# A change to a kernel

A Trainium2 kernel in raw Bass. Each change is traced through the code before it is run; then its result is given, and at the end why.

## The inputs

From the reference program:

~~~python
kernel_name = 'mk_conv_preact_d2_conv_nhwc256_r2_291665'
_drawn_inputs = setup_inputs
def setup_inputs(seed: int=0):
    np.random.seed(seed)
    _w = jnp.asarray
    def _rec_inputs():
        import jax
        import jax.numpy as jnp
        _gk = jax.random.key(seed)
        x = 7.22e-05 + 1 * jax.random.normal(jax.random.fold_in(_gk, 1), (32, 32, 32, 128), jnp.float32)
        return x
    x = _rec_inputs()
    def _L0_conv_setup():
        import jax, jax.numpy as jnp
        import numpy as np
        B, V, H, CIN, S = (32, 32, 32, 128, 128)
        key = jax.random.key(seed)
        k1, k2 = jax.random.split(key)
        x = jax.random.normal(k1, (B, V, H, CIN), dtype=jnp.float32)
        accumulators = jax.random.uniform(k2, (V, H, CIN, S), dtype=jnp.float32, minval=0.1, maxval=1.1)
        return {'x': x, 'accumulators': accumulators}
    _L0_conv_all = _L0_conv_setup()
    _L0_conv_in = {k: v for k, v in _L0_conv_all.items() if k in ('accumulators',)}
    del _L0_conv_all
    def _L1_conv_setup():
        import jax, jax.numpy as jnp
        import numpy as np
        NEG_SLOPE = 0.01
        LN_EPS = 1e-05
        L2_EPS = 1e-12
        key = jax.random.key(seed)
        ks = jax.random.split(key, 8)
        B, T, N, C = (16, 32, 32, 128)
        local_feat = jax.random.normal(ks[0], (B, T, N, C), dtype=jnp.float32)
        global_feat = jax.random.normal(ks[1], (B, C), dtype=jnp.float32)
        pos = jax.random.normal(ks[2], (B, T * N, 3), dtype=jnp.float32)
        adj_w = jax.random.normal(ks[3], (C, C), dtype=jnp.float32) * (1.0 / np.sqrt(C))
        affine_w = jax.random.normal(ks[4], (C, C), dtype=jnp.float32) * np.sqrt(2.0 / C)
        affine_b = jnp.zeros((C,), dtype=jnp.float32)
        ln_g = jnp.ones((C,), dtype=jnp.float32)
        ln_b = jnp.zeros((C,), dtype=jnp.float32)
        return {'local_feat': local_feat, 'global_feat': global_feat, 'pos': pos, 'adj_w': adj_w, 'affine_w': affine_w, 'affine_b': affine_b, 'ln_g': ln_g, 'ln_b': ln_b}
    _L1_conv_all = _L1_conv_setup()
    _L1_conv_in = {k: v for k, v in _L1_conv_all.items() if k in ('global_feat', 'pos', 'adj_w', 'affine_w', 'affine_b', 'ln_g', 'ln_b')}
    del _L1_conv_all
    return {'x': x, 'L0_conv_accumulators': _L0_conv_in['accumulators'], 'L1_conv_global_feat': _L1_conv_in['global_feat'], 'L1_conv_pos': _L1_conv_in['pos'], 'L1_conv_adj_w': _L1_conv_in['adj_w'], 'L1_conv_affine_w': _L1_conv_in['affine_w'], 'L1_conv_affine_b': _L1_conv_in['affine_b'], 'L1_conv_ln_g': _L1_conv_in['ln_g'], 'L1_conv_ln_b': _L1_conv_in['ln_b']}
def setup_inputs(seed=0):
    import zlib
    import numpy as np
    out = dict(_drawn_inputs(seed))
    spreads = {'L1_conv_affine_b': (0.0, 0.1), 'L1_conv_ln_g': (1.0, 0.2), 'L1_conv_ln_b': (0.0, 0.1)}
    factors = {}
    for name, (base, spread) in spreads.items():
        noise = np.random.default_rng([zlib.crc32(name.encode()), seed]).standard_normal(out[name].shape)
        drawn = base * np.exp(spread * noise) if base else spread * noise
        out[name] = jnp.asarray(drawn.astype(out[name].dtype))
    for name, factor in factors.items():
        out[name] = (out[name] * factor).astype(out[name].dtype)
    return out
~~~

## The kernel

This version passes the check below. Parts that the changes do not touch are left out, as marked.

~~~python
from contextlib import ExitStack
import concourse.bass as bass
import numpy as np
from concourse import mybir
F32 = mybir.dt.float32
F32R = mybir.dt.float32r
I32 = mybir.dt.int32
ALU = mybir.AluOpType
ACT = mybir.ActivationFunctionType
AX = mybir.AxisListType
P = 128
B = 32
NPOS = 1024
C = 128
G = 32
GC = C // G
GN_EPS, LN_EPS, NORM_MIN, SLOPE, SHARP = 1e-5, 1e-5, 1e-12, 0.01, 5.0
LIMIT = 24.0
KAPPA = LN_EPS**0.5
Q = 4
CJ = 4
CP = Q * CJ
NCH = NPOS // CP
# ... lines 24 to 30 left out
NS = 12
BATCHES = ((0, 0, 16), (0, 16, 26), (0, 26, 32), (1, 0, 4), (1, 4, 32))
TT = NPOS // P
HW = NPOS // 2
HT = TT // 2
UN = 2 * TT
RING = 4
LAG = 4
PAIR_ROOM = (5, 1, 2)
PAIRS = len(PAIR_ROOM)
AWAY = 6
BACK = 10
CAST = (3, 7, 11, 14)
QR = NPOS // Q
QH = HW // Q
def casts_before(g):
    return (g // UN) * len(CAST) + sum(k < g % UN for k in CAST)
def build(nc, x, acc, adj_w, aff_w, aff_b, ln_g, ln_b, out, norm_rows, factor_rows):
    ctx = ExitStack()
    with ctx:
        def sem(name):
            return ctx.enter_context(nc.semaphore(name))
        def sb(name, shape, dt=F32, c=ctx):
            return c.enter_context(nc.sbuf_tensor(name, shape, dt))
        X = sb("X", [P, B, NPOS])
        ident = sb("ident", [P, P])
        Ac = sb("Ac", [P, C])
        b1 = sb("b1", [P, C])
        Dm = sb("Dm", [P, 32])
# ... lines 60 to 62 left out
        lbc = sb("lbc", [P, 1])
        gcol = sb("gcol", [P, 1])
        gsum = sb("gsum", [P, B])
        RS = sb("RS", [P, B])
        NB = sb("NB", [P, B])
# ... lines 68 to 70 left out
        same_group = sb("same_group", [P, P], c=l0)
        gvar = sb("gvar", [P, B], c=l0)
        mean = sb("mean", [P, B], c=l0)
        vv = sb("vv", [P, B], c=l0)
        yr = sb("yr", [P, B], c=l0)
        Wt = sb("Wt", [P, WS, CP, C], c=l0)
        LL = sb("LL", [P, 2, 2, CJ * C], c=l0)
# ... lines 78 to 93 left out
        NU = sb("NU", [P, 2, HW], c=l1)
        ZB = sb("ZB", [P, NPOS], c=l1)
        SQ = sb("SQ", [P, NPOS], c=l1)
        nTh = sb("nTh", [P, 2, NPOS], F32R, l1)
        nTl = sb("nTl", [P, 2, NPOS], F32R, l1)
# ... lines 99 to 104 left out
        n2x = sb("n2x", [P, QR], c=l1)
        n2y = sb("n2y", [P, QR], c=l1)
# ... lines 107 to 110 left out
        room = [X[:, B - AWAY + i, :] for i in range(AWAY)]
        ZT = [ZB[:, :], room[0]]
        pairs = [room[i].rearrange("p (t c) -> p t c", t=2) for i in PAIR_ROOM]
        hf = room[3].rearrange("p (e c) -> p e c", e=2)
        qms = [room[4][:, 2 * QH * e:2 * QH * (e + 1)].rearrange("p (t c) -> p t c", t=2) for e in (0, 1)]
        qa = room[4][:, 4 * QH:5 * QH]
        Op, F = OpF[:, 0, :], OpF[:, 1, :]
        ga, gy = SQ[:, 0:HW], SQ[:, HW:2 * HW]
# ... lines 119 to 126 stand in the diff
        W0, W1 = PS[:, 6, :], PS[:, 7, :]
        params_loaded = sem("params_loaded")
# ... lines 129 to 136 left out
        stat_pieces = sem("stat_pieces")
        away_read = sem("away_read")
        stat_steps = sem("stat_steps")
# ... lines 140 to 146 left out
        x_added = sem("x_added")
        spilled = [sem(f"spilled{i}") for i in range(AWAY)]
        returned = sem("returned")
        n2_kept = sem("n2_kept")
        q_kept = sem("q_kept")
        z_ready = sem("z_ready")
        sq_ready = sem("sq_ready")
        n2_made = sem("n2_made")
        n2_clamped = sem("n2_clamped")
# ... lines 156 to 161 stand in the diff
        queries_made = sem("queries_made")
        uTh_ready = sem("uTh_ready")
        uTl_ready = sem("uTl_ready")
        values_made = sem("values_made")
        hf_ready = sem("hf_ready")
# ... lines 167 to 172 left out
        attended = sem("attended")
        output_taken = sem("output_taken")
# ... lines 175 to 178 left out
        output_weighted = sem("output_weighted")
        output_centred = sem("output_centred")
# ... lines 181 to 186 stand in the diff
        g_dve = sem("g_dve")
# ... lines 188 to 193 stand in the diff
            return e * (1 + b % 2)
        def hslot(b, e):
            return 2 * (b % 2) + e
        def place(b):
            return b if b < B - AWAY else b - (B - AWAY)
# ... lines 199 to 212 left out
        def _(sp):
# ... lines 214 to 220 left out
            for ch in range(NCH):
                if ch >= WS:
                    sp.wait_ge(products_ready, ch - WS + 1)
                sp.dma_start(Wt[:, ch % WS, :, :], acc[ch, :, :].rearrange("k (i s) -> k i s", s=C))\
                    .then_inc(weights_loaded[ch % WS], 16)
            def spill(i):
                sp.dma_start(out[B - AWAY + i, :, :], room[i]).then_inc(spilled[i], 16)
# ... lines 228 to 236 stand in the diff
                sp.wait_ge(q_steps, 4 * (n + 1))
                sp.dma_start(factor_rows[n, :, :].rearrange("t (q n) -> q t n", q=Q), qms[e][0:P:32, :, :])\
                    .then_inc(q_kept, 16)
                sp.wait_ge(q_kept, 16 * (n + 1))
                if n >= 2:
                    sp.wait_ge(output_centred, n - 1)
                else:
                    sp.wait_ge(stat_steps, 5 * NS)
                sp.dma_start(fac_of(n), factor_rows[n, 1:2, :].broadcast_to([P, HW])).then_inc(rq_loaded[e], 16)
                sp.dma_start(NU[:, e, :], factor_rows[n, 0:1, :].broadcast_to([P, HW])).then_inc(rq_loaded[e], 16)
            def store(b, e):
                sp.wait_ge(residual_added, 2 * b + e + 1)
                sp.dma_start(out[b, :, half(e)], X[:, place(b), half(e)]).then_inc(stored, 16)
            def bring_back(i):
                sp.dma_start(X[:, i, :], out[B - AWAY + i, :, :]).then_inc(returned, 16)
            def attention():
                sp.wait_ge(x_added, NCH)
                for i in range(AWAY):
                    spill(i)
# ... lines 256 to 272 stand in the diff
                    sp.wait_ge(g_dve, b * GD + 5)
                    for q in range(Q):
                        sp.dma_start(SQ[:, q * QR:(q + 1) * QR], broadcast(n2y[32 * q:32 * q + 1, :])).then_inc(g_dma, 16)
# ... lines 276 to 288 left out
        def _(pool):
# ... lines 290 to 305 left out
            def difference(c):
                pool.wait_ge(logs_ready, c + 1)
                pool.tensor_tensor(LL[:, c % 2, 0, :], LL[:, c % 2, 0, :], LL[:, c % 2, 1, :], ALU.subtract)\
                    .then_inc(diff_ready, 1)
            for c in range(NCH):
# ... lines 311 to 317 stand in the diff
                pool.tensor_tensor(nTl[:, b % 2, :], SQ[:, :], nTh[:, b % 2, :].bitcast(F32),
                                   ALU.subtract).then_inc(nTl_ready, 1)
# ... lines 320 to 331 left out
            def add_residual(b, e):
                n = 2 * b + e
                pool.wait_ge(leaky_done, n + 1)
                xv = X[:, place(b), half(e)]
                pool.tensor_tensor(xv, xv, out_of(n), ALU.add).then_inc(residual_added, 1)
            def attention():
# ... lines 338 to 344 stand in the diff
                        values_lower(b + 1, 0)
                        tokens_lower(b + 1)
                        values_lower(b + 1, 1)
# ... lines 348 to 353 stand in the diff
            with pool.If(bounded == 1):
                attention()
            with pool.Else():
                pool.wait_ge(stat_steps, 5 * NS)
        @block.scalar
        def _(act):
# ... lines 360 to 362 left out
            def roots(i):
                _, lo, hi = BATCHES[i]
                act.wait_ge(stat_steps, NS * i + 8)
                act.activation(yr[:, lo:hi], vv[:, lo:hi], ACT.Ln).then_inc(stat_roots, 1)
                act.wait_ge(stat_roots, 2 * i + 1)
                act.activation(yr[:, lo:hi], yr[:, lo:hi], ACT.Exp, scale=-0.5).then_inc(stat_roots, 1)
            def exps(g, images):
                for b in images:
                    act.activation(ET[:, g % 2, b, :], X[:, b, g * GP:(g + 1) * GP], ACT.Exp,
                                   bias=NB[:, b:b + 1], scale=RS[:, b:b + 1]).then_inc(exps_ready, 1)
# ... lines 373 to 384 left out
            for c in range(NCH):
                g, i = divmod(c, GCH)
                if g + 1 < NGR:
                    if i == 0 and g:
# ... lines 389 to 395 stand in the diff
                elif b == 1:
                    act.wait_ge(spilled[0], 16)
                    act.wait_ge(away_read, 1)
                else:
                    if b == BATCHES[3][2]:
                        act.wait_ge(stat_steps, 5 * NS)
                    act.wait_ge(nT_ready, b - 1)
                    act.wait_ge(values_made, 2 * (b - 1))
                if b == B - AWAY:
                    act.wait_ge(returned, 16 * AWAY)
                act.activation(ZT[b % 2], X[:, place(b), :], ACT.Square, bias=NB[:, b:b + 1], scale=RS[:, b:b + 1])\
                    .then_inc(sq_ready, 1)
            def norm_roots(b):
# ... lines 409 to 416 stand in the diff
                act.activation(nTh[:, b % 2, :], SQ[:, :], ACT.Copy).then_inc(nTh_ready, 1)
            def queries_upper(b, e):
                act.wait_ge(queries_made, 2 * b + e + 1)
                if b and e == 0:
                    act.wait_ge(logits_ready, UN * (b - 1) + TT)
                act.activation(uTh[:, uslot(b, e), :], W0, ACT.Copy).then_inc(uTh_ready, 1)
            def values_upper(b, e):
                act.wait_ge(hf_ready, 2 * b + e + 1)
                if b >= 2:
                    act.wait_ge(attended, UN * (b - 2) + TT + HT * (e + 1))
                act.activation(hh[:, hslot(b, e), :, :].rearrange("p t c -> p (t c)"), hf[:, e, :], ACT.Copy)\
                    .then_inc(hh_ready, 1)
# ... lines 429 to 437 left out
            def take_output(b, e):
                n = 2 * b + e
                act.wait_ge(attended, UN * b + (e + 1) * TT)
                if n >= PAIRS:
# ... lines 442 to 448 stand in the diff
                n = 2 * b + e
                act.wait_ge(q_made, n + 1)
                if n:
                    act.wait_ge(q_steps, 4 * n)
                else:
                    act.wait_ge(spilled[4], 16)
                act.activation(qa, (W0, W1)[e][:, QH:2 * QH], ACT.Ln).then_inc(q_roots, 1)
                act.wait_ge(q_roots, 2 * n + 1)
                if b:
                    act.wait_ge(q_kept, 16 * (n - 1))
                act.activation(qms[e][:, 1, :], qa, ACT.Exp, scale=-0.5).then_inc(q_roots, 1)
            def affine(b, e):
# ... lines 461 to 488 stand in the diff
                                take_output(b - 1, 1)
                                deviation_roots(b - 1, 0)
# ... lines 491 to 498 left out
                        if k == 9 and b + 1 < B:
                            queries_upper(b + 1, 0)
                        if k == 10 and b + 3 < B:
                            token_squares(b + 3)
                        if k == 12 and b + 1 < B:
# ... lines 504 to 512 stand in the diff
                    d, p, a = b * GD, b * GPE, b * GA
                    act.wait_ge(g_dve, d + 1)
                    act.activation(SQ[:, :], ZB[:, :], ACT.Square).then_inc(g_act, 1)
# ... lines 516 to 519 left out
                    for t in range(TT):
                        act.wait_ge(g_dve, d + (GD_PREP + t * GD_TILE + 2))
                        act.activation(ZB[:, :], PS[:, 0:2, :].rearrange("p a c -> p (a c)"), ACT.Exp,
                                       bias=gnm[:, :], scale=SHARP).then_inc(g_act, 1)
# ... lines 524 to 536 left out
        def _(dve):
# ... lines 538 to 552 left out
            def parts(i):
                turn, lo, hi = BATCHES[i]
                return st[:, lo:hi, 0:PIECES[turn], :].rearrange("p b m (e s) -> p b m e s", s=3)
            def deviation(i, away):
# ... lines 557 to 563 stand in the diff
            def batch_sums(i):
                _, lo, hi = BATCHES[i]
                dve.wait_ge(stat_pieces, i + 1)
                if i:
                    dve.wait_ge(stat_sums, 2 * i)
                dve.tensor_reduce(gsum[:, lo:hi], parts(i)[:, :, :, :, 1], AX.XY, ALU.add).then_inc(stat_steps, 1)
            def batch_squares(i, away=False):
# ... lines 571 to 580 stand in the diff
                                  mean[:, lo:hi].unsqueeze(2).unsqueeze(3).broadcast_to([P, hi - lo, pieces, 2]),
                                  ALU.subtract).then_inc(stat_steps, 1)
                dve.wait_ge(stat_steps, at + 3)
                dve.tensor_tensor(d, d, d, ALU.mult).then_inc(stat_steps, 1)
                dve.wait_ge(stat_steps, at + 4)
                dve.tensor_reduce(gvar[:, lo:hi], d, AX.XY, ALU.add).then_inc(stat_steps, 1)
                dve.tensor_reduce(gsum[:, lo:hi], parts(i)[:, :, :, :, 2], AX.XY, ALU.add).then_inc(stat_steps, 1)
                dve.wait_ge(stat_steps, at + 6)
                dve.scalar_tensor_tensor(out=gsum[:, lo:hi], in0=gvar[:, lo:hi], scalar=float(NPOS // (2 * pieces)),
                                         in1=gsum[:, lo:hi], op0=ALU.mult, op1=ALU.add).then_inc(stat_steps, 1)
# ... lines 591 to 597 stand in the diff
                at = NS * i
                v, y, a = vv[:, lo:hi], yr[:, lo:hi], gvar[:, lo:hi]
                dve.wait_ge(stat_roots, 2 * i + 2)
                dve.scalar_tensor_tensor(out=a, in0=v, scalar=-0.5, in1=y, op0=ALU.mult, op1=ALU.mult)\
                    .then_inc(stat_steps, 1)
                dve.wait_ge(stat_steps, at + 9)
                dve.tensor_tensor(a, a, y, ALU.mult).then_inc(stat_steps, 1)
                dve.wait_ge(stat_steps, at + 10)
                dve.scalar_tensor_tensor(out=RS[:, lo:hi], in0=a, scalar=1.5, in1=y, op0=ALU.add, op1=ALU.mult)\
                    .then_inc(stat_steps, 1)
                dve.wait_ge(stat_steps, at + 11)
                dve.scalar_tensor_tensor(out=NB[:, lo:hi], in0=mean[:, lo:hi], scalar=-1.0, in1=RS[:, lo:hi],
                                         op0=ALU.mult, op1=ALU.mult).then_inc(stat_steps, 1)
            for i in range(LOADS):
                dve.wait_ge(image_loaded[i], 16)
                for b in range(i * IPL, (i + 1) * IPL):
                    for m in range(PIECES[0]):
                        done = piece(0, m, b)
                if (i + 1) * IPL in [hi for _, _, hi in BATCHES[0:3]]:
                    done.then_inc(stat_pieces, 1)
                for at, batch in ((7, 0), (12, 1)):
# ... lines 619 to 622 left out
                    if i == at + 2:
                        batch_variances(batch)
                        batch_scales(batch)
            batch_sums(2)
            batch_squares(2)
            batch_variances(2)
# ... lines 629 to 635 stand in the diff
                    .then_inc(x_added, 1)
                m, i = divmod(c, per)
                if m:
                    if i == 0:
# ... lines 640 to 664 stand in the diff
                                         op1=ALU.mult).then_inc(n2_steps, 1)
                dve.wait_ge(n2_steps, 3 * b + 1)
                dve.tensor_tensor(n2a[:, :], n2a[:, :], n2y[:, :], ALU.mult).then_inc(n2_steps, 1)
                dve.wait_ge(n2_steps, 3 * b + 2)
                dve.scalar_tensor_tensor(out=n2y[:, :], in0=n2a[:, :], scalar=1.5, in1=n2y[:, :], op0=ALU.add,
                                         op1=ALU.mult).then_inc(n2_steps, 1)
            def queries_lower(b, e):
                dve.wait_ge(uTh_ready, 2 * b + e + 1)
                dve.tensor_tensor(uTl[:, uslot(b, e), :], W0, uTh[:, uslot(b, e), :].bitcast(F32), ALU.subtract)\
                    .then_inc(uTl_ready, 1)
            def values_full(b, e):
                dve.wait_ge(values_made, 2 * b + e + 1)
                if b:
                    dve.wait_ge(hl_ready, 2 * (b - 1) + e + 1)
                elif e == 0:
                    dve.wait_ge(spilled[3], 16)
                dve.tensor_tensor(hf[:, e, :].rearrange("p (t c) -> p t c", c=C), W1.rearrange("p (t c) -> p t c", c=C),
                                  b1[:, :].unsqueeze(1).broadcast_to([P, HT, C]), ALU.add).then_inc(hf_ready, 1)
# ... lines 683 to 693 left out
            def inverse_deviations(b, e):
# ... lines 695 to 707 left out
                dve.tensor_tensor(qms[e][:, 0, :], w[:, 0:QH], y, ALU.mult).then_inc(q_steps, 1)
            def leaky(b, e):
                n = 2 * b + e
                dve.wait_ge(affine_done, n + 1)
# ... lines 712 to 755 stand in the diff
                        if k == 3 and b + 1 < B:
                            values_full(b + 1, 1)
                        if k == 4 and 1 <= b <= B:
                            inverse_deviations(b - 1, 0)
# ... lines 760 to 764 left out
                        if k == 9 and b + 1 < B:
                            queries_lower(b + 1, 0)
                        if k == 9 and b + 2 < B:
# ... lines 768 to 775 stand in the diff
                    xb = X[:, bass.ds(b, 1), :].rearrange("c o n -> c (o n)")
# ... lines 777 to 820 left out
                    for e in (0, 1):
# ... lines 822 to 844 left out
                        xv = X[:, bass.ds(b, 1), half(e)].rearrange("c o n -> c (o n)")
                        dve.tensor_tensor(xv, xv, F[:, :], ALU.add).then_inc(g_dve, 1)
            dve.wait_ge(flag_ready, 1)
            bounded = dve.value_load(flag[0:1, 0:1], min_val=0, max_val=1)
# ... lines 849 to 854 stand in the diff
                batch_variances(4)
                batch_scales(4)
                dve.wait_ge(stat_steps, 5 * NS)
                general()
        @block.tensor
        def _(pe):
# ... lines 861 to 869 left out
            pe.matmul(SETUP[0:32, 3 * C:3 * C + 1], ones[:, :], col[:, :], start=True, stop=True).then_inc(bound_summed, 1)
# ... lines 871 to 877 stand in the diff
                    sum_groups(i, h)
# ... lines 879 to 886 left out
            def products(c):
# ... lines 888 to 891 left out
                for j in range(CJ):
                    for q in range(Q):
                        last = pe.matmul(PS[32 * q:32 * q + 32, 2 * u, j * C:(j + 1) * C],
# ... lines 895 to 897 left out
            def transposes(c):
# ... lines 899 to 902 left out
                for j in range(CJ):
                    last = pe.transpose(TR[u][:, j * C:(j + 1) * C], LL[:, u, 0, j * C:(j + 1) * C], ident[:, :])
                last.then_inc(transposed, 1)
            for c in range(NCH + 2):
                if c < NCH:
                    sums(c)
                if c >= 2:
# ... lines 910 to 917 stand in the diff
                return pe.matmul(out_, ll, rh, start=False, stop=stop)
            def norms_into(w, squares):
                for q in range(Q):
                    last = pe.matmul(w[32 * q:32 * q + 32, 0:QR], ones[:, :], squares[:, q * QR:(q + 1) * QR],
                                     start=True, stop=True)
                return last
            def moments_into(w, pair):
                for q in range(Q):
                    last = pe.matmul(w[32 * q:32 * q + 32, 0:2 * QH], Dm[:, :], pair[:, :, q * QH:(q + 1) * QH],
                                     start=True, stop=True)
                return last
            def values_into(w, z, e):
                for t in range(HT):
                    last = pe.matmul(w[:, t * C:(t + 1) * C], z[:, (e * HT + t) * C:(e * HT + t + 1) * C], Ac[:, :],
                                     start=True, stop=True)
                return last
            def norms(b):
                pe.wait_ge(sq_ready, b + 1)
                if b >= 3:
# ... lines 937 to 948 stand in the diff
                        pe.wait_ge(n2_clamped, b + 2)
                    else:
                        pe.wait_ge(q_steps, 4 * (2 * (b - 2)) + 4)
                h = half(e)
                three(W0, Whi[:, :], Wlo[:, :], nTh[:, b % 2, h], nTl[:, b % 2, h]).then_inc(queries_made, 1)
            def values(b, e):
                if e:
                    pe.wait_ge(hf_ready, 2 * b + 1)
                else:
                    pe.wait_ge(z_ready, b + 1)
                    if b >= 3:
# ... lines 960 to 965 stand in the diff
                g = UN * b + k
# ... lines 967 to 974 left out
            def attend(g):
                b, k = divmod(g, UN)
# ... lines 977 to 982 stand in the diff
                s, t = hslot(b, m // HT), m % HT
                three(OO[e], hh[:, s, t, :], hl[:, s, t, :], Ph[:, g % RING, :], Pl[:, g % RING, :],
                      start=m == 0, stop=m == TT - 1).then_inc(attended, 1)
            def moments(b, e):
                n = 2 * b + e
                pe.wait_ge(output_taken, 2 * (n + 1))
                if e == 0:
                    pe.wait_ge(uTl_ready, 2 * min(b + 1, B - 1) + 2)
                elif b + 2 < B:
                    pe.wait_ge(hf_ready, 2 * (b + 2) + 2)
                elif b:
# ... lines 994 to 1018 stand in the diff
                        if k == 3 and 1 <= b <= B:
                            moments(b - 1, 0)
                        if k == 7 and b + 2 < B:
                            norms(b + 2)
                        if k == 7 and 1 <= b <= B:
                            moments(b - 1, 1)
                        if k == 9 and b + 1 < B:
# ... lines 1026 to 1031 stand in the diff
                    pe.wait_ge(g_act, a + 1)
                    norms_into(W1, SQ[:, :]).then_inc(g_pe, 1)
# ... lines 1034 to 1040 left out
                    for t in range(TT):
# ... lines 1042 to 1058 left out
                        for m in range(TT):
# ... lines 1060 to 1062 left out
                            last = pe.matmul(o, hl[:, s, r, :].bitcast(F32), pt, start=False, stop=m == TT - 1)
                        last.then_inc(g_pe, 1)
                    for e in (0, 1):
                        at = GD_PREP + TT * GD_TILE + e * GD_FIN
                        pe.wait_ge(g_dve, d + (at + 2))
                        spread = Dm[:, 0:1].broadcast_to([P, P])
                        pe.matmul(W1, spread, F[:, :], start=True, stop=True).then_inc(g_pe, 1)
                        pe.matmul(W0, spread, Op[:, :], start=True, stop=True).then_inc(g_pe, 1)
                    pe.wait_ge(g_dve, d + GD)
            pe.wait_ge(flag_ready, 1)
            bounded = pe.value_load(flag[0:1, 0:1], min_val=0, max_val=1)
# ... lines 1074 to 1081 stand in the diff
    import concourse.bacc as bacc
    from concourse.bass_utils import run_bass_kernel_spmd
# ... lines 1084 to 1101 left out
~~~

## The check

Each version is built for the chip and then run in the instruction-level simulator with its race detector on. The run must end, and the outputs must be finite and agree with the reference within bounds. A version can fail by a data race, a semaphore race, a deadlock, NaN or inf, wrong values, a read of memory that it has not written, or a refusal by the build. The simulator fills memory that was never written with NaN and refuses most reads of bytes that still belong to an earlier tile.

## Change 1, to the kernel above

~~~diff
--- before.py
+++ after.py
@@ -119,8 +119,6 @@
         GT = OpF[:, :, :].rearrange("p t c -> p (t c)")
         PS = ctx.enter_context(nc.psum_tensor("PS", [P, 8, 512], F32))
         TR = [PS[:, i, :] for i in (4, 5)]
-        MISC = PS[:, 6, :]
-        LATE = PS[:, 5, :]
         SETUP = PS[:, 7, :]
         SL = [PS[:, i, :] for i in range(RING)]
         OO = [PS[:, i, :] for i in (4, 5)]
@@ -156,6 +154,8 @@
         n2_roots = sem("n2_roots")
         n2_steps = sem("n2_steps")
         rn_loaded = sem("rn_loaded")
+        first_spread = sem("first_spread")
+        first_half = [sem(f"first_half{i}") for i in range(3)]
         nT_ready = sem("nT_ready")
         nTh_ready = sem("nTh_ready")
         nTl_ready = sem("nTl_ready")
@@ -181,6 +181,9 @@
         affine_done = sem("affine_done")
         leaky_done = sem("leaky_done")
         residual_added = sem("residual_added")
+        last_steps = sem("last_steps")
+        last_spread = sem("last_spread")
+        last_centred = sem("last_centred")
         stored = sem("stored")
         g_pe = sem("g_pe")
         g_act = sem("g_act")
@@ -188,6 +191,13 @@
         g_dma = sem("g_dma")
         NCONST = 9
         block = ctx.enter_context(nc.Block())
+        def sums_of(i):
+            return W1 if i == 4 else W0
+        def norms_of(b):
+            return OO[0] if b == 1 else W0
+        LAST = 8
+        last_out, last_sq = [pairs[(2 * B - 1) % PAIRS][:, t, :] for t in (0, 1)]
+        last_y = NU[:, 1, :]
         def half(e):
             return slice(e * HW, (e + 1) * HW)
         def uslot(b, e):
@@ -228,9 +238,8 @@
             def load_rn(b):
                 sp.wait_ge(n2_steps, 3 * (b + 1))
                 sp.dma_start(norm_rows[b, :].rearrange("(q n) -> q n", q=Q), n2y[0:P:32, :]).then_inc(n2_kept, 16)
-                sp.wait_ge(n2_kept, 16 * (b + 1))
-                if b:
-                    sp.wait_ge(nTl_ready, b)
+                sp.wait_ge(n2_kept, 16 * b)
+                sp.wait_ge(nTl_ready, b)
                 sp.dma_start(SQ[:, :], norm_rows[b:b + 1, :].broadcast_to([P, NPOS])).then_inc(rn_loaded, 16)
             def load_rq(b, e):
                 n = 2 * b + e
@@ -256,17 +265,22 @@
                 for b in range(-2, B + 2):
                     if b >= 2:
                         store(b - 2, 0)
-                        store(b - 2, 1)
+                        if b - 2 < B - 1:
+                            store(b - 2, 1)
                     if b == BACK:
                         sp.wait_ge(stored, 16 * 2 * (BACK - 1))
                         for i in range(AWAY):
                             sp.wait_ge(spilled[i], 16)
                             bring_back(i)
-                    if 1 <= b <= B:
+                    if 1 <= b < B:
                         load_rq(b - 1, 0)
                         load_rq(b - 1, 1)
-                    if b + 2 < B:
+                    if b == B - 1:
+                        load_rq(b, 0)
+                    if 1 <= b + 2 < B:
                         load_rn(b + 2)
+                sp.wait_ge(last_steps, LAST)
+                sp.dma_start(out[B - 1, :, half(1)], X[:, place(B - 1), half(1)]).then_inc(stored, 16)
                 sp.wait_ge(stored, 16 * 2 * B)
             def general():
                 with sp.Fori(0, B) as b:
@@ -311,7 +325,7 @@
                 difference(c)
             def unit_tokens(b):
                 pool.wait_ge(z_ready, b + 1)
-                pool.wait_ge(rn_loaded, 16 * (b + 1))
+                pool.wait_ge(rn_loaded, 16 * b)
                 pool.tensor_tensor(SQ[:, :], ZT[b % 2], SQ[:, :], ALU.mult).then_inc(nT_ready, 1)
             def tokens_lower(b):
                 pool.wait_ge(nTh_ready, b + 1)
@@ -338,7 +352,7 @@
                 for e in (0, 1):
                     values_lower(0, e)
                 for b in range(B + 2):
-                    if b >= 2:
+                    if 2 <= b <= B:
                         add_residual(b - 2, 1)
                     if b + 1 < B:
                         unit_tokens(b + 1)
@@ -348,6 +362,7 @@
                     if 1 <= b <= B:
                         scale_output(b - 1, 0)
                         add_residual(b - 1, 0)
+                    if 1 <= b < B:
                         scale_output(b - 1, 1)
             pool.wait_ge(flag_ready, 1)
             bounded = pool.value_load(flag[0:1, 0:1], min_val=0, max_val=1)
@@ -389,7 +404,6 @@
                         act.wait_ge(products_ready, GCH * g)
                     exps(g + 1, range(i * per, (i + 1) * per))
                 logs(c)
-            roots(3)
             def token_squares(b):
                 if b == 0:
                     act.wait_ge(stat_steps, 4 * NS)
@@ -409,8 +423,10 @@
                 act.wait_ge(n2_clamped, b + 1)
                 act.activation(n2a[:, :], n2x[:, :], ACT.Ln).then_inc(n2_roots, 1)
                 act.wait_ge(n2_roots, 2 * b + 1)
-                if b:
-                    act.wait_ge(n2_kept, 16 * b)
+                if b == 1:
+                    act.wait_ge(first_spread, 2)
+                elif b:
+                    act.wait_ge(n2_kept, 16 * (b - 1))
                 act.activation(n2y[:, :], n2a[:, :], ACT.Exp, scale=-0.5).then_inc(n2_roots, 1)
             def tokens_upper(b):
                 act.wait_ge(nT_ready, b + 1)
@@ -442,7 +458,6 @@
                     act.wait_ge(residual_added, n - PAIRS + 1)
                 else:
                     act.wait_ge(spilled[PAIR_ROOM[n]], 16)
-                    act.wait_ge(stat_steps, 5 * NS)
                 act.activation(out_of(n), OO[e], ACT.Copy).then_inc(output_taken, 1)
                 act.activation(fac_of(n), OO[e], ACT.Square).then_inc(output_taken, 1)
             def deviation_roots(b, e):
@@ -461,28 +476,52 @@
                 n = 2 * b + e
                 act.wait_ge(output_centred, n + 1)
                 act.activation(out_of(n), fac_of(n), ACT.Identity, bias=lbc[:, :], scale=gcol[:, :]).then_inc(affine_done, 1)
+            def first_upper():
+                act.wait_ge(first_half[0], 1)
+                act.activation(nTh[:, 0, half(0)], SQ[:, half(0)], ACT.Copy).then_inc(first_half[1], 1)
+                act.wait_ge(nT_ready, 1)
+                act.activation(nTh[:, 0, half(1)], SQ[:, half(1)], ACT.Copy).then_inc(nTh_ready, 1)
             def opening():
+                roots(3)
                 token_squares(0)
+                token_squares(1)
                 norm_roots(0)
-                token_squares(1)
-                for e in (0, 1):
-                    values_upper(0, e)
-                tokens_upper(0)
-                token_squares(2)
+                first_upper()
                 norm_roots(1)
-                for e in (0, 1):
-                    queries_upper(0, e)
+                queries_upper(0, 0)
+                values_upper(0, 0)
+            def closing():
+                n = 2 * B - 1
+                affine(B - 2, 1)
+                act.wait_ge(attended, UN * B)
+                act.wait_ge(residual_added, n - PAIRS + 1)
+                act.activation(last_sq, OO[1], ACT.Square).then_inc(output_taken, 1)
+                act.wait_ge(last_spread, 1)
+                act.wait_ge(output_centred, n - 2)
+                act.activation(last_y, SL[0], ACT.Ln).then_inc(last_steps, 1)
+                act.wait_ge(last_steps, 1)
+                act.activation(last_y, last_y, ACT.Exp, scale=-0.5).then_inc(last_steps, 1)
+                affine(B - 1, 0)
+                act.wait_ge(last_centred, 1)
+                act.activation(last_out, last_sq, ACT.Identity, bias=lbc[:, :], scale=gcol[:, :]).then_inc(affine_done, 1)
             def attention():
                 opening()
-                for b in range(B + 2):
+                for b in range(B):
                     for k in range(UN):
                         if b < B:
                             weights(b, k)
-                        if k == 2 and b == 0:
-                            roots(4)
+                        if b == 0:
+                            if k == 0:
+                                queries_upper(0, 1)
+                            if k == 1:
+                                values_upper(0, 1)
+                            if k == 2:
+                                token_squares(2)
+                            if k == 14:
+                                roots(4)
                         if k == 0 and b >= 2:
                             affine(b - 2, 1)
-                        if k == 1 and b + 1 < B:
+                        if k == (1 if b else 3) and b + 1 < B:
                             values_upper(b + 1, 0)
                         if k == 3:
                             if 1 <= b <= B:
@@ -504,9 +543,13 @@
                             queries_upper(b + 1, 1)
                         if k == 12 and b < B:
                             take_output(b, 0)
-                        if k == 13 and 1 <= b <= B:
+                        if k == 13 and 1 <= b:
                             affine(b - 1, 0)
+                        if k == 15 and b == B - 1:
+                            deviation_roots(b, 0)
+                closing()
             def general():
+                roots(3)
                 roots(4)
                 act.wait_ge(stat_steps, 5 * NS)
                 with act.Fori(0, B) as b:
@@ -557,7 +600,7 @@
                 turn, lo, hi = BATCHES[i]
                 pieces = PIECES[turn]
                 if away:
-                    return room[1][:, 0:8 * (hi - lo)].rearrange("p (b m e) -> p b m e", m=pieces, e=2)
+                    return room[4][:, 5 * QH:5 * QH + 8 * (hi - lo)].rearrange("p (b m e) -> p b m e", m=pieces, e=2)
                 if turn:
                     return dev[:, lo:hi, :, :]
                 return st[:, lo:hi, 2, 0:4].rearrange("p b (m e) -> p b m e", e=2)
@@ -571,10 +614,10 @@
                 turn, lo, hi = BATCHES[i]
                 pieces, at, d = PIECES[turn], NS * i, deviation(i, away)
                 dve.wait_ge(stat_sums, 2 * i + 1)
-                dve.tensor_scalar(mean[:, lo:hi], (LATE if i == 4 else MISC)[:, lo:hi], 1.0 / (2 * pieces * GC), None, ALU.mult)\
+                dve.tensor_scalar(mean[:, lo:hi], sums_of(i)[:, lo:hi], 1.0 / (2 * pieces * GC), None, ALU.mult)\
                     .then_inc(stat_steps, 1)
                 if away:
-                    dve.wait_ge(spilled[1], 16)
+                    dve.wait_ge(spilled[4], 16)
                     dve.wait_ge(away_read, 1)
                 dve.wait_ge(stat_steps, at + 2)
                 dve.tensor_tensor(d, parts(i)[:, :, :, :, 1],
@@ -591,7 +634,7 @@
             def batch_variances(i):
                 _, lo, hi = BATCHES[i]
                 dve.wait_ge(stat_sums, 2 * i + 2)
-                dve.tensor_scalar(vv[:, lo:hi], (LATE if i == 4 else MISC)[:, B + lo:B + hi], 1.0 / (NPOS * GC), GN_EPS, ALU.mult, ALU.add)\
+                dve.tensor_scalar(vv[:, lo:hi], sums_of(i)[:, B + lo:B + hi], 1.0 / (NPOS * GC), GN_EPS, ALU.mult, ALU.add)\
                     .then_inc(stat_steps, 1)
             def batch_scales(i):
                 _, lo, hi = BATCHES[i]
@@ -629,7 +672,7 @@
             batch_scales(2)
             per = NCH // PIECES[1]
             ipc = B // per
-            for c in range(NCH):
+            def add_logs(c):
                 dve.wait_ge(transposed, c + 1)
                 xc = X[:, :, c * CP:(c + 1) * CP].rearrange("p b (q j) -> p b q j", j=CJ)
                 dve.tensor_tensor(xc, TR[c % 2].rearrange("p (j q b) -> p b q j", j=CJ, q=Q), xc, ALU.add)\
@@ -640,25 +683,29 @@
                         dve.wait_ge(x_added, per * m)
                     for b in range(i * ipc, (i + 1) * ipc):
                         piece(1, m - 1, b)
-            dve.wait_ge(x_added, NCH)
+            for c in range(NCH - 1):
+                add_logs(c)
             def last_pieces(lo, hi):
                 for b in range(lo, hi):
                     done = piece(1, PIECES[1] - 1, b)
                 return done
-            last_pieces(0, 4).then_inc(stat_pieces, 1)
-            batch_sums(3)
-            last_pieces(B - AWAY, B - AWAY + 2)
-            batch_squares(3)
-            last_pieces(B - AWAY + 2, B).then_inc(away_read, 1)
-            batch_variances(3)
-            batch_scales(3)
+            def first_statistics():
+                add_logs(NCH - 1)
+                dve.wait_ge(x_added, NCH)
+                last_pieces(0, 4).then_inc(stat_pieces, 1)
+                batch_sums(3)
+                last_pieces(B - AWAY, B - AWAY + 2)
+                batch_squares(3)
+                last_pieces(B - AWAY + 2, B).then_inc(away_read, 1)
+                batch_variances(3)
+                batch_scales(3)
             def tokens(b):
                 dve.wait_ge(n2_made, b + 1)
                 dve.tensor_scalar(ZT[b % 2], X[:, place(b), :], RS[:, b:b + 1], NB[:, b:b + 1], ALU.mult, ALU.add)\
                     .then_inc(z_ready, 1)
             def clamp(b):
                 dve.wait_ge(n2_made, b + 1)
-                dve.tensor_scalar(n2x[:, :], W0[:, 0:QR], NORM_MIN**2, None, ALU.max).then_inc(n2_clamped, 1)
+                dve.tensor_scalar(n2x[:, :], norms_of(b)[:, 0:QR], NORM_MIN**2, None, ALU.max).then_inc(n2_clamped, 1)
             def inverse_norms(b):
                 dve.wait_ge(n2_roots, 2 * b + 2)
                 dve.scalar_tensor_tensor(out=n2a[:, :], in0=n2x[:, :], scalar=-0.5, in1=n2y[:, :], op0=ALU.mult,
@@ -712,44 +759,79 @@
                 dve.scalar_tensor_tensor(out=out_of(n), in0=out_of(n), scalar=SLOPE, in1=out_of(n), op0=ALU.mult,
                                          op1=ALU.max).then_inc(leaky_done, 1)
             def first_tokens():
-                dve.wait_ge(z_ready, 1)
-                dve.wait_ge(rn_loaded, 16)
-                dve.tensor_tensor(SQ[:, :], ZT[0], SQ[:, :], ALU.mult).then_inc(nT_ready, 1)
+                for e in (0, 1):
+                    dve.wait_ge(first_spread, e + 1)
+                    dve.tensor_tensor(SQ[:, half(e)], SL[e], ZT[0][:, half(e)], ALU.mult)\
+                        .then_inc((first_half[0], nT_ready)[e], 1)
             def first_tokens_lower():
-                dve.wait_ge(nTh_ready, 1)
-                dve.tensor_tensor(nTl[:, 0, :], SQ[:, :], nTh[:, 0, :].bitcast(F32), ALU.subtract).then_inc(nTl_ready, 1)
+                for e in (0, 1):
+                    dve.wait_ge((first_half[1], nTh_ready)[e], 1)
+                    dve.tensor_tensor(nTl[:, 0, half(e)], SQ[:, half(e)], nTh[:, 0, half(e)].bitcast(F32), ALU.subtract)\
+                        .then_inc((first_half[2], nTl_ready)[e], 1)
             def opening():
-                last_pieces(4, 8)
+                first_statistics()
+                last_pieces(4, 7)
                 clamp(0)
                 tokens(0)
-                last_pieces(8, 10)
                 inverse_norms(0)
-                last_pieces(10, 16)
-                values_full(0, 0)
-                last_pieces(16, 20)
-                values_full(0, 1)
                 clamp(1)
-                tokens(1)
                 first_tokens()
-                last_pieces(20, 22)
                 first_tokens_lower()
                 inverse_norms(1)
                 queries_lower(0, 0)
-                last_pieces(22, B - AWAY).then_inc(stat_pieces, 1)
-                batch_sums(4)
-                queries_lower(0, 1)
-                batch_squares(4, away=True)
+                tokens(1)
+                values_full(0, 0)
+            def closing():
+                n = 2 * B - 1
+                leaky(B - 2, 1)
+                dve.wait_ge(attended, UN * B)
+                dve.wait_ge(residual_added, n - PAIRS + 1)
+                dve.tensor_copy(last_out, OO[1]).then_inc(output_taken, 1)
+                dve.wait_ge(last_steps, 2)
+                dve.scalar_tensor_tensor(out=SL[0], in0=SL[0], scalar=-0.5, in1=last_y, op0=ALU.mult, op1=ALU.mult)\
+                    .then_inc(last_steps, 1)
+                dve.wait_ge(last_steps, 3)
+                dve.tensor_tensor(SL[0], SL[0], last_y, ALU.mult).then_inc(last_steps, 1)
+                dve.wait_ge(last_spread, 2)
+                dve.wait_ge(output_taken, 2 * (n + 1))
+                dve.tensor_tensor(last_out, last_out, SL[1], ALU.subtract).then_inc(last_steps, 1)
+                dve.wait_ge(last_steps, 4)
+                dve.scalar_tensor_tensor(out=last_y, in0=SL[0], scalar=1.5, in1=last_y, op0=ALU.add, op1=ALU.mult)\
+                    .then_inc(last_steps, 1)
+                leaky(B - 1, 0)
+                dve.wait_ge(last_steps, 6)
+                dve.tensor_tensor(last_sq, last_out, last_y, ALU.mult).then_inc(last_centred, 1)
+                dve.wait_ge(affine_done, n + 1)
+                dve.scalar_tensor_tensor(out=last_out, in0=last_out, scalar=SLOPE, in1=last_out, op0=ALU.mult,
+                                         op1=ALU.max).then_inc(last_steps, 1)
+                dve.wait_ge(last_steps, 7)
+                xv = X[:, place(B - 1), half(1)]
+                dve.tensor_tensor(xv, xv, last_out, ALU.add).then_inc(last_steps, 1)
             def attention():
                 opening()
-                for b in range(B + 2):
+                for b in range(B):
                     for k in range(UN):
                         if b < B:
                             weights(b, k)
-                        if k == 1 and b == 0:
-                            batch_variances(4)
-                        if k == 3 and b == 0:
-                            batch_scales(4)
-                        if k == 0 and b + 1 < B:
+                        if b == 0:
+                            if k == 0:
+                                queries_lower(0, 1)
+                            if k == 1:
+                                values_full(0, 1)
+                            if k < 10:
+                                lo = 7 + 2 * k
+                                done = last_pieces(lo, min(lo + 2, B - AWAY))
+                            if k == 9:
+                                done.then_inc(stat_pieces, 1)
+                            if k == 10:
+                                batch_sums(4)
+                            if k == 11:
+                                batch_squares(4, away=True)
+                            if k == 13:
+                                batch_variances(4)
+                            if k == 15:
+                                batch_scales(4)
+                        if k == (0 if b else 2) and b + 1 < B:
                             values_full(b + 1, 0)
                         if k == 0 and b >= 2:
                             leaky(b - 2, 1)
@@ -768,8 +850,11 @@
                             inverse_norms(b + 2)
                         if k == 12 and b + 1 < B:
                             queries_lower(b + 1, 1)
-                        if k == 13 and 1 <= b <= B:
+                        if k == 13 and 1 <= b:
                             leaky(b - 1, 0)
+                        if k == 15 and b == B - 1:
+                            inverse_deviations(b, 0)
+                closing()
             def general():
                 with dve.Fori(0, B) as b:
                     d, p, a = b * GD, b * GPE, b * GA
@@ -849,6 +934,7 @@
             with dve.If(bounded == 1):
                 attention()
             with dve.Else():
+                first_statistics()
                 last_pieces(4, B - AWAY).then_inc(stat_pieces, 1)
                 batch_sums(4)
                 batch_squares(4)
@@ -871,7 +957,7 @@
             def sum_groups(i, h):
                 _, lo, hi = BATCHES[i]
                 pe.wait_ge(stat_steps, NS * i + (1, 7)[h])
-                pe.matmul((LATE if i == 4 else MISC)[:, h * B + lo:h * B + hi], same_group[:, :], gsum[:, lo:hi], start=True, stop=True)\
+                pe.matmul(sums_of(i)[:, h * B + lo:h * B + hi], same_group[:, :], gsum[:, lo:hi], start=True, stop=True)\
                     .then_inc(stat_sums, 1)
             for i in range(3):
                 for h in (0, 1):
@@ -910,8 +996,6 @@
                     transposes(c - 2)
                 if c < NCH:
                     products(c)
-            for h in (0, 1):
-                sum_groups(3, h)
             def three(out_, lh, ll, rh, rl, start=True, stop=True):
                 pe.matmul(out_, lh, rh, start=start, stop=False)
                 pe.matmul(out_, lh, rl, start=False, stop=False)
@@ -937,12 +1021,21 @@
                     pe.wait_ge(q_steps, 4 * (2 * (b - 3)) + 4)
                 elif b == 2:
                     pe.wait_ge(uTl_ready, 2)
-                elif b == 1:
-                    pe.wait_ge(n2_clamped, 1)
-                norms_into(W0, ZT[b % 2]).then_inc(n2_made, 1)
+                norms_into(norms_of(b), ZT[b % 2]).then_inc(n2_made, 1)
+            def first_norms_spread():
+                for e in (0, 1):
+                    if e == 0:
+                        pe.wait_ge(n2_steps, 3)
+                    for q in (2 * e, 2 * e + 1):
+                        last = pe.matmul(SL[e][:, q % 2 * QR:(q % 2 + 1) * QR], ident[:, 32 * q:32 * q + 1].broadcast_to([P, P]),
+                                         n2y[:, :], start=True, stop=True)
+                    last.then_inc(first_spread, 1)
             def queries(b, e):
                 if e:
                     pe.wait_ge(uTl_ready, 2 * b + 1)
+                    pe.wait_ge(nTl_ready, b + 1)
+                elif b == 0:
+                    pe.wait_ge(first_half[2], 1)
                 else:
                     pe.wait_ge(nTl_ready, b + 1)
                     if b + 1 < B:
@@ -960,6 +1053,8 @@
                         pe.wait_ge(q_steps, 4 * (2 * (b - 3) + 1) + 4)
                     elif b:
                         pe.wait_ge(hf_ready, 2 * b)
+                    if b == 2:
+                        pe.wait_ge(stat_steps, 4 * NS + 8)
                 values_into(W1, ZT[b % 2], e).then_inc(values_made, 1)
             def logits(b, k):
                 e, m = divmod(k, TT)
@@ -977,6 +1072,8 @@
                 e, m = divmod(k, TT)
                 if m == 0 and b:
                     pe.wait_ge(output_taken, 2 * (2 * (b - 1) + e + 1))
+                elif g == 0:
+                    pe.wait_ge(n2_clamped, 2)
                 if k % HT == 0 and k < TT:
                     pe.wait_ge(hl_ready, 2 * b + k // HT + 1)
                 pe.wait_ge(weights_split, g + 1)
@@ -994,25 +1091,41 @@
                     pe.wait_ge(q_steps, 4 * (n - 2) + 4)
                 moments_into((W0, W1)[e], pairs[n % PAIRS]).then_inc(q_made, 1)
             def opening():
+                for h in (0, 1):
+                    sum_groups(3, h)
                 norms(0)
-                for e in (0, 1):
-                    values(0, e)
                 norms(1)
+                first_norms_spread()
                 queries(0, 0)
-                sum_groups(4, 0)
-                queries(0, 1)
+                values(0, 0)
+            def closing():
+                for g in range(UN * B - LAG, UN * B):
+                    attend(g)
+                n = 2 * B - 1
+                pe.wait_ge(output_taken, 2 * (n + 1))
+                spread = Dm[:, 0:1].broadcast_to([P, P])
+                for w, v in ((0, last_sq), (1, last_out)):
+                    pe.matmul(SL[w], spread, v, start=True, stop=True).then_inc(last_spread, 1)
             def attention():
                 opening()
-                for b in range(B + 2):
+                for b in range(B):
                     for k in range(UN):
                         g = UN * b + k - LAG
                         if 0 <= g < UN * B:
                             attend(g)
                         if b < B:
                             logits(b, k)
-                        if k == 1 and b == 0:
-                            sum_groups(4, 1)
-                        if k == 0 and b + 1 < B:
+                        if b == 0:
+                            if k == 0:
+                                queries(0, 1)
+                            if k == 1:
+                                values(0, 1)
+                            if k == 13:
+                                pe.wait_ge(hf_ready, 4)
+                                sum_groups(4, 0)
+                            if k == 15:
+                                sum_groups(4, 1)
+                        if k == (0 if b else 2) and b + 1 < B:
                             values(b + 1, 0)
                         if k == 3 and b + 1 < B:
                             values(b + 1, 1)
@@ -1026,6 +1139,9 @@
                             queries(b + 1, 0)
                         if k == 12 and b + 1 < B:
                             queries(b + 1, 1)
+                        if k == 15 and b == B - 1:
+                            moments(b, 0)
+                closing()
             def general():
                 with pe.Fori(0, B) as b:
                     d, a = b * GD, b * GA
@@ -1074,8 +1190,9 @@
             with pe.If(bounded == 1):
                 attention()
             with pe.Else():
-                for h in (0, 1):
-                    sum_groups(4, h)
+                for i in (3, 4):
+                    for h in (0, 1):
+                        sum_groups(i, h)
                 general()
 def kernel(x, L0_conv_accumulators, L1_conv_global_feat, L1_conv_pos, L1_conv_adj_w, L1_conv_affine_w,
            L1_conv_affine_b, L1_conv_ln_g, L1_conv_ln_b):
~~~

### Trace

1. The diff in order.
 - `MISC`, `LATE` go; `sums_of(4)` is W1 (bank 7), the others W0 (bank 6); `norms_of(1)` is OO[0] (bank 4).
 - New semaphores: `first_spread`, `first_half[0..2]`, `last_steps`, `last_spread`, `last_centred`.
 - SP: `load_rn` runs from b=1; `load_rq(31,0)` moves to b=31; `load_rq(31,1)` goes; the last half is stored on `last_steps` 8.
 - Pool: `rn_loaded` 16*b; no scale or residual for n=63.
 - ACT: `roots(3)` moves into the branches; new `first_upper`, `closing`; the `stat_steps` wait leaves `take_output`.
 - DVE: `add_logs(63)` and batch 3 move into the branches; batch 4 is spread over image 0; deviations move to room[4]; closing tail.
 - PE: `first_norms_spread`, moved sums, closing tail.

2. Norm counts. SP stores rows 1, 2, ...; `load_rn(1)` waits `n2_kept` 16 and `nTl_ready` 1, and `load_rn(31)` waits 496 and 31. `unit_tokens(1)` waits `rn_loaded` 16. ACT's `norm_roots(2)` waits `n2_kept` 16, the store of row 1. For b=1 the reader of n2y is PE, and `first_spread` 2 covers it. The counts agree.

3. `first_norms_spread`. Column 32q of `ident` broadcast to 128 columns selects row 32q of n2y. q=0,1 fill SL[0][0:512] and q=2,3 fill SL[1]. `norms_into` with 32-row outputs filled all 128 rows of n2y, so nothing is unwritten. `n2_steps` 3 orders the read. The second start=True clears bits and leaves data; nothing accumulates. Banks 0 and 1 were last read by the logs, which come before the last transposes.

4. Does `first_tokens` lack a wait for DVE's own ZT[0] write, now that `z_ready` is gone? `first_spread` follows `n2_steps` 3, incremented by a DVE instruction behind `tokens(0)` in a strict FIFO. SQ half 0 goes to ACT on `first_half[0]`, back on `first_half[1]`, then `first_half[2]`; half 1 uses nT, nTh and nTl_ready. One PSUM input per instruction is legal.

5. Is n2a overwritten too early by `norm_roots(1)`? ACT has passed `first_half[0]`, which follows `n2_steps` 3, so DVE's third step has read it. n2x is rewritten by `clamp(1)` after `n2_roots` 2.

6. `queries(0,0)` starts with half 0 only. Logits m=0 use tokens 0..127, inside half 0. `queries(0,1)` at k=0 then waits `nTl_ready` 1, before logits k=1 reuses SL[1] and long before m=4. `nTl_ready` also follows both DVE reads of SL. Bank 4: `attend(0)` waits `n2_clamped` 2. `norms(1)` enters bank 4 after `spilled[0]`, behind x_added 64.

7. Opening, for a cycle. PE: sums(3), norms 0 and 1, spread, queries, values. DVE: clamp 0, tokens 0, inverse 0, clamp 1, first_tokens, lower, inverse 1, queries_lower, tokens 1, values_full. ACT: squares 0 and 1, roots 0, first_upper, roots 1, upper. Each wait points to an earlier step. Pool's `values_lower(0,1)` needs k=1 of ACT and DVE, which do not need Pool first; `values_full(1,0)` at k=2 needs `hl_ready` 1.

8. ZT[0] reuse: `token_squares(2)` at k=2 waits `nT_ready` 1 and `values_made` 2; PE's values(0,1) is at k=1, so this closes.

9. Batch 4. Pieces: 4..6, then lo=7+2k gives 7..24 for k=0..8 and 25 at k=9, which covers 4..25. `batch_squares(4)` at DVE k=11 waits for `sum_groups(4,0)` at PE k=13. PE's logits 13 and attend 9 need weights 9; queries(1,1) needs DVE k=9. All precede the DVE block. Variances at k=13 wait for PE k=15, needing weights 11; ACT roots at k=14 then feed DVE k=15. No cycle appears.

10. W1 for batch 4: `hf_ready` 4 means values(1,1) was read. The next W1 write is values(2,0), which waits 4*NS+8. Steps are sum 1, mean 2, three deviation steps to 5, sum 6, combine 7, variance 8, so 8 is the last W1 read.

11. Deviations: QH=128, columns 640..863 of room[4]; qms take 0..511 and qa 512..639. They are disjoint, and `spilled[4]` and `away_read` guard them. The pairs no longer hold deviations, so the wait removed from `take_output` protected nothing remaining there. Statistics now live longer; NU loads still wait 5*NS and `token_squares(4)` too. The placement of `st` is left out; no guess is made.

12. PE k=15, b=31: `moments(31,0)` writes W0. Was W0 of n=60 read? The printed `uTl_ready` 64 does not show it. It also waits `output_taken` 126, and ACT's take_output(31,0) follows deviation_roots(30,1), which waits `q_steps` 4*61=244, the end of n=60. The order is transitive. Its pair is written by `take_output` at k=12. SP's `load_rq(31,0)` waits `q_steps` 252 and `output_centred` 61.

13. Closing buffers: 63%3=0, last user n=60; `residual_added` 61 frees it on both ACT and DVE. last_y is NU[:,1,:], last read by scale n=61. The printed wait is 61, one short, but `affine(30,1)` ahead of it waited 62. SL[0], SL[1] held logits 508 and 509, already split by DVE before their attends, which wait `weights_split`.

14. Counts. `output_taken` is 126 before the closing attends, since PE waited for it, so DVE cannot increment early; the Square and the copy bring 128, the only value awaited. `last_steps`: ACT 1, 2; DVE 3, 4, 5, 6, 7, 8. Wait 4 sees DVE's own ordered increments. The Newton form is the same as for the norms. ACT overwrites last_out after `last_centred`, and DVE waits `affine_done` 64.

15. Pool at b=32 does residual 61, scale 62, residual 62. Stores are 63 plus one, matching 16*64. DVE's leaky(31,0) needs ACT's affine(31,0), which follows Exp and needs Pool only. No cycle.

16. ACT's Square and DVE's copy both read OO[1], bank 5, with no order between them. The Trainium skill (PSUM page) states that reads by two engines on one bank and quadrant collide on hardware. Both are reads, so no value depends on their order as a memory race; whether the detector counts a read pair cannot be told from the printed lines.

17. Else branches: DVE runs first_statistics and batch 4, ACT roots(3) and roots(4), PE sums 3 and 4. All counts match.

18. Forecast: values, counts and waits hold together. The riskiest new access is the double read of OO[1] in closing. PE's reads of last_sq and last_out are ordered by `pe.wait_ge(output_taken, 2 * (n + 1))`; only the read pair stays open. A pass is expected, with a bank conflict as the main alternative.

Verdict before the run: it passes the check (chance of passing: 68 in 100).

### Result

The version failed with a data race.

~~~text
PsumBankConflict: PSUM bank conflict (core 0): DVE READ(PS) and the earlier Activation READ(PS) both use PSUM bank 5, partitions 0-31, and nothing orders them: the earlier instruction is Activation instruction #1799 and engine DVE is only synchronized with Activation instructions through #1798.
Prior Instruction I-5464 : ACT Activation wait:S[residual_added]>=61 out=[dt.float32@X_set+32256:[[32768, 128], [1, 512]]] in=[dt.float32@PS_set+2560:[[4096, 128], [1, 512]], 0, 1, 0] func=ActivationFunctionType.Square  update:S[output_taken]++1
Current Instruction I-9109 : DVE TensorCopy wait:S[residual_added]>=61 out=[dt.float32@X_set+31744:[[32768, 128], [1, 512]]] in=[dt.float32@PS_set+2560:[[4096, 128], [1, 512]]]  update:S[output_taken]++1
~~~

## Trying a fix

Step 16 found this: Activation #1799 is the Square of OO[1], bank 5, DVE's copy is the other reader, and DVE is ordered only through #1798. The copy must wait for the Square's own increment, the 127th of `output_taken`, since ACT made the first 126.

~~~diff
--- before.py
+++ after.py
@@ -787,4 +787,5 @@
                 dve.wait_ge(attended, UN * B)
                 dve.wait_ge(residual_added, n - PAIRS + 1)
+                dve.wait_ge(output_taken, 2 * n + 1)
                 dve.tensor_copy(last_out, OO[1]).then_inc(output_taken, 1)
                 dve.wait_ge(last_steps, 2)
~~~

With n=63 the wait is for 127, which only the Square can supply, so the two reads of bank 5 are ordered. The copy still brings the 128 that PE and DVE await. The Square needs only attends, `residual_added` 61 and `output_centred` 62, none behind DVE's copy, so no cycle arises. The remaining closing steps have not yet been shown to run; a second fault there, or one in a left-out line, is the main risk. Chance of passing: 87 in 100.

The patched version passed the check.

The pass confirms that DVE's copy now follows ACT's Square on bank 5; the patched version was not run on a chip. The patch cures the fault. It gives up only the overlap of those two reads and keeps the copy on DVE. The text before the run says that "The copy must wait for the Square's own increment"; the opposite order, the Square waiting for the copy, would also separate them.

## Why change 1 failed

The deciding rule is on the Trainium skill's PSUM page: two engines may not access one bank and quadrant at once, reads against reads included. Before the change `take_output` made both reads on ACT, whose queue is strict FIFO, so the two reads needed no wait between engines.

A chip would be harmed where the two reads overlap: the page measured a `PSUM_COLLISION` error, status 1004, and mostly wrong read data when such reads overlap.

The trace in hindsight. Step 16 found the exact pair and the page's rule, then concluded: "Both are reads, so no value depends on their order as a memory race". The same page says that colliding reads mostly return wrong data. The step also left open "whether the detector counts a read pair", although the page makes no exception for reads.

Step 18 then forecast a pass with the read pair still open. The printed waits already decided it: `closing` on both engines waits on identical `attended` and `residual_added` values, and DVE's later `output_taken` wait of 128 comes after its copy.

Steps 12 and 13 hold. Step 14 counted the two increments without asking whether their two reads could overlap. In the patched version the same count gives the order: DVE's wait for 127 can be met only by the Square.

To carry over. When a change gives two engines accesses to one PSUM bank and quadrant, as here by moving a read to VectorE, check that waits order the two accesses. Two reads conflict as a read and a write do, and waiting on the same producer does not order them.
